# A change to a kernel

A Trainium2 kernel in Tile for eight cores. Each change is traced through the code before it is run; then its result is given, and at the end why.

## The inputs

From the reference program:

~~~python
kernel_name = 'mk_macaron_d1_jaxref_r4_0d79b4'
~~~

The reference program's inputs, by name, type and shape, before any split over the cores:

~~~text
L0_attn_x: bfloat16 [8, 512, 256]
L0_attn_Wk: bfloat16 [64, 256]
L0_attn_bk: bfloat16 [64]
L0_attn_Wv: bfloat16 [256, 256]
L0_attn_bv: bfloat16 [256]
L0_attn_Wq: bfloat16 [64, 256]
L0_attn_bq: bfloat16 [64]
L0_attn_gamma: bfloat16 [256]
L0_attn_beta: bfloat16 [256]
L0_ffn_wqkv: bfloat16 [2, 256, 1536]
L0_ffn_q_scale: bfloat16 [2, 64]
L0_ffn_k_scale: bfloat16 [2, 64]
L0_ffn_wo: bfloat16 [2, 512, 256]
L0_ffn_ln_g: bfloat16 [2, 256]
L0_ffn_ln_b: bfloat16 [2, 256]
L0_ffn_w1: bfloat16 [2, 256, 1364]
L0_ffn_b1: bfloat16 [2, 1364]
L0_ffn_w2: bfloat16 [2, 682, 256]
L0_ffn_b2: bfloat16 [2, 256]
~~~

## The kernel

This version passes the check below.

~~~python
import ml_dtypes
import numpy as np
import concourse.bass as bass
from concourse import mybir
DT = mybir.dt
BF = DT.bfloat16
F32 = DT.float32
ALU = mybir.AluOpType
AF = mybir.ActivationFunctionType
AX = mybir.AxisListType
P = 128
NW = 4
H = 8
DH = 64
HT = 114
HID = 682
LR = 0.01
def input_shard_spec():
    return {"L0_attn_x": (("core_a", "core_b", "hbm"), None, None)}
def _tables():
    n = 512
    half = np.arange(0, DH, 2, dtype=np.float64)
    inv = 1.0 / 10000.0 ** (half / DH)
    t = np.arange(n, dtype=np.float64)
    fr = t[:, None] * inv[None, :]
    fr = np.concatenate([fr, fr], -1)
    base = (half + 0.4 * DH) / (1.4 * DH)
    power = (t - n // 2) / 64.0
    sc = base[None, :] ** power[:, None]
    sc = np.concatenate([sc, sc], -1)
    cos, sin = np.cos(fr), np.sin(fr)
    sgn = np.concatenate([-np.ones(32), np.ones(32)])[None, :]
    tab = 1024.0 * np.stack([8.0 * cos * sc, cos / sc, 8.0 * sgn * sin * sc, sgn * sin / sc], 1)
    tab = tab.reshape(NW, P, 4, DH).transpose(1, 0, 2, 3)
    return np.ascontiguousarray(tab.reshape(P, NW * 4 * DH)).astype(np.float32)
def _masks():
    s = np.arange(P)[:, None]
    t = np.arange(P)[None, :]
    same = lambda n: (s // n) == (t // n)
    low = t < s
    ms = [s == t, same(2) & low, same(2) & (t > s), same(8) & ~same(2) & low, same(32) & ~same(8) & low, ~same(32) & low]
    f = lambda m: np.ascontiguousarray(np.stack(m, 1).reshape(P, -1))
    return f([m * 1.0 for m in ms]).astype(ml_dtypes.bfloat16), f([(t > s) * LR]).astype(np.float32)
def kernel(tc, ins, outs):
    from contextlib import ExitStack
    with ExitStack() as ctx:
        _Kernel(tc, ins, outs, ctx).run()
class _Kernel:
    def __init__(self, tc, ins, outs, ctx):
        self.tc, self.nc, self.ins, self.out = tc, tc.nc, ins, outs[0]
        e = ctx.enter_context
        self.const = e(tc.sbuf_pool(name="const", bufs=1))
        self.work = e(tc.sbuf_pool(name="work", bufs=2))
        self.ps = e(tc.psum_pool(name="ps", bufs=1))
        self.uid = 0
        self.gate = None
        self.acts = []
        self.sfx = ""
    def nosync(self, later, earlier, why="order"):
        self.tc.add_manual_dep(
            later.ins,
            earlier.ins.name,
            mybir.DependencyInfo(mybir.DependencyClass.NoSync, mybir.DependencyReason.DATA),
            reason=why,
        )
    def act_phase(self, set_name):
        ld = self.nc.scalar.preload_act_table_set(set_name)
        for a in self.acts:
            self.nosync(ld, a)
        self.acts = []
        self.gate = ld
    def tact(self, *a, **k):
        i = self.nc.scalar.activation(*a, **k)
        self.nosync(i, self.gate)
        self.acts.append(i)
        return i
    def wt(self, shape, dtype, tag, bufs=None):
        self.uid += 1
        kw = {} if bufs is None else {"bufs": bufs}
        sfx = self.sfx
        if sfx[:1] == "w" and tag in ("sq", "qn", "t1", "t2", "on", "oT", "zq", "xb", "pr2", "ss", "rsq", "lnq", "xnb"):
            sfx = f"p{int(sfx[1]) % 2}"
        tag += sfx
        return self.work.tile(shape, dtype, name=f"{tag}_{self.uid}", tag=tag, **kw)
    def ct(self, shape, dtype, name):
        return self.const.tile(shape, dtype, name=name)
    def pone(self, shape, dtype=F32, tag="B"):
        self.uid += 1
        bufs = {"A": 3, "B": 2, "C": 2, "D": 1}[tag]
        return self.ps.tile(shape, dtype, name=f"p{tag}{self.uid}", tag=tag, bufs=bufs)
    def setup(self):
        nc, ins, ct = self.nc, self.ins, self.ct
        dma = nc.sync.dma_start
        self.x0 = ct([P, NW, 256], BF, "x0")
        xr = ins["L0_attn_x"].rearrange("o (w p) f -> p (o w) f", p=P)
        for hf in range(2):
            dma(out=self.x0[:, 2 * hf : 2 * hf + 2, :], in_=xr[:, 2 * hf : 2 * hf + 2, :])
        wq = [ct([P, 2, 1536], BF, f"wqkv{l}") for l in range(2)]
        wqs = [ins["L0_ffn_wqkv"][l].rearrange("(k p) n -> p k n", p=P) for l in range(2)]
        for k in range(2):
            (nc.scalar.dma_start if k else dma)(out=wq[0][:, k, 0:1024], in_=wqs[0][:, k, 0:1024])
        qk = ct([P, 2, 2, DH], BF, "qks")
        for j, nm in enumerate(("L0_ffn_q_scale", "L0_ffn_k_scale")):
            dma(out=qk[:, j, :, :], in_=ins[nm].rearrange("(o l) d -> o l d", o=1).broadcast_to([P, 2, DH]))
        tab = ct([P, NW, 4, DH], F32, "tab")
        tabd = nc.inline_tensor(_tables(), name="xpos_tables")
        dma(out=tab[:], in_=tabd[:, :].rearrange("p (w q d) -> p w q d", w=NW, q=4))
        dma(out=wq[0][:, :, 1024:1536], in_=wqs[0][:, :, 1024:1536])
        self.wqkv = wq
        self.wo, self.w2 = [], []
        self.w1r = [self.wev[:, 2728 * l : 2728 * l + 2728].rearrange("p (k n) -> p k n", k=2) for l in range(2)]
        for l in range(2):
            self.wo.append(ct([P, 4, 256], BF, f"wo{l}"))
            self.w2.append(ct([HT, 6, 256], BF, f"w2_{l}"))
        cols = ct([P, 3, 2, 2], BF, "cols")
        b1r = ct([HT, 2, 2, 6], BF, "b1r")
        nc.vector.memset(b1r[:], 0.0)
        self.b2b = ct([P, 256], BF, "b2b")
        wraw = ct([P, 3, 256], BF, "wraw")
        gb = ct([P, 2, 2], BF, "gb")
        bkq = ct([64, 2], BF, "bkq")
        brow = ct([1, 320], BF, "brow")
        self.mk = ct([P, 6, P], BF, "mk")
        self.mkf = ct([P, P], F32, "mkf")
        mb, mf = _masks()
        for l in range(2):
            if l:
                dma(out=wq[1][:], in_=wqs[1])
            dma(out=self.wo[l][:], in_=ins["L0_ffn_wo"][l].rearrange("(k p) n -> p k n", p=P))
            dma(out=self.w1r[l], in_=ins["L0_ffn_w1"][l].rearrange("(k p) n -> p k n", p=P))
            if l == 0:
                for j, nm in enumerate(("L0_ffn_ln_g", "L0_ffn_ln_b", "L0_ffn_b2")):
                    dma(out=cols[:, j, :, :].rearrange("p l k -> p (l k)"), in_=ins[nm].rearrange("l (k p) -> p (l k)", p=P))
                bsrc = ins["L0_ffn_b1"].rearrange("l (j n) -> (l j) n", j=2)
                bdst = b1r[:].rearrange("p l j i -> p (l j) i")
                for q in range(4):
                    dma(out=bdst[:, q, 0:5], in_=bsrc[q, 0:570].rearrange("(i p) -> p i", p=HT))
                dma(out=bdst[0:112, :, 5], in_=bsrc[:, 570:682].rearrange("q p -> p q"))
            dma(out=self.w2[l][:, 0:5, :], in_=ins["L0_ffn_w2"][l, 0:570, :].rearrange("(i p) n -> p i n", p=HT))
            dma(out=self.w2[l][0:112, 5, :], in_=ins["L0_ffn_w2"][l, 570:682, :])
            if l == 0:
                dma(out=self.b2b[:], in_=ins["L0_ffn_b2"][1:2, :].broadcast_to([P, 256]))
        dma(out=wraw[0:64, 0, :], in_=ins["L0_attn_Wk"][:, :])
        dma(out=wraw[64:128, 0, :], in_=ins["L0_attn_Wq"][:, :])
        dma(out=wraw[:, 1:3, :], in_=ins["L0_attn_Wv"].rearrange("(k p) n -> p k n", p=P))
        for j, nm in enumerate(("L0_attn_gamma", "L0_attn_beta")):
            dma(out=gb[:, j, :], in_=ins[nm].rearrange("(k p) -> p k", p=P))
        dma(out=bkq[:, 0:1], in_=ins["L0_attn_bk"].rearrange("(p o) -> p o", o=1))
        dma(out=bkq[:, 1:2], in_=ins["L0_attn_bq"].rearrange("(p o) -> p o", o=1))
        dma(out=brow[:, 0:256], in_=ins["L0_attn_bv"].rearrange("(o n) -> o n", o=1))
        dma(out=brow[:, 256:320], in_=ins["L0_attn_bk"].rearrange("(o n) -> o n", o=1))
        dma(out=self.mk[:], in_=nc.inline_tensor(mb, name="ttt_masks")[:, :].rearrange("p (m t) -> p m t", m=6))
        dma(out=self.mkf[:], in_=nc.inline_tensor(mf, name="ttt_masks_f")[:, :])
        self.raw_ttt = (wraw, gb, bkq, brow)
        self.cols, self.b1r = cols, b1r
        pl = nc.gpsimd
        idt = ct([P, P], BF, "ident")
        pl.memset(idt[:], 0.0)
        pl.affine_select(
            out=idt[:], in_=idt[:], pattern=[[-1, P]], compare_op=ALU.not_equal, fill=1.0, base=0, channel_multiplier=1
        )
        self.ident = idt[:]
        self.act_phase("natural_log_exp_and_others")
        self.xres = [ct([P, 1540], BF, f"xres{i}") for i in range(4)]
        for t in self.xres:
            pl.memset(t[:, 512:513], 0.0)
        self.xi = 0
        self.qz = [ct([P, 4, 2, P], BF, f"qz{i}") for i in range(NW)]
        self.vA = {}
        for l in range(2):
            for w in range(NW):
                v = ct([P, H, 66], BF, f"vA{l}_{w}")
                pl.memset(v[:, :, 64:65], 1.0)
                self.vA[l, w] = v
        self.mhalf = ct([P, 16], F32, "mhalf")
        pl.memset(self.mhalf[:], -0.5)
        self.cmask = ct([P, 2, P], BF, "cmask")
        self.pmask = ct([P, 2, P], BF, "pmask")
        for t, sg in ((self.cmask, 1), (self.pmask, -1)):
            pl.memset(t[:], 0.0)
            pl.affine_select(
                out=t[:], in_=t[:], pattern=[[0, 2], [sg, P]], compare_op=ALU.is_ge, fill=-1e30, base=0, channel_multiplier=-sg
            )
        self.ones128 = ct([P, P], BF, "ones128")
        nc.vector.memset(self.ones128[:], 1.0)
        self.onesM = ct([P, 1], BF, "onesM")
        nc.vector.memset(self.onesM[:], 1.0 / 256)
        self.recs = ct([P, 4, NW * H], F32, "recs")
        self.tab, self.qk = tab, qk
        for t in self.qz:
            pl.memset(t[0:64, :, 1, :], 0.0)
            pl.memset(t[64:128, :, 0, :], 0.0)
        self.ctab = [ct([P, NW, 2, DH], BF, f"ctab{l}") for l in range(2)]
        self.stab = [ct([P, NW, 2, DH], BF, f"stab{l}") for l in range(2)]
        self.shift = []
    def tables(self, l):
        nc, ct, tab = self.nc, self.ct, self.tab
        c, s = self.ctab[l], self.stab[l]
        for j in range(2):
            qb = self.qk[:, j, l, :].unsqueeze(1).broadcast_to([P, NW, DH])
            nc.gpsimd.tensor_tensor(c[:, :, j, :], tab[:, :, j, :], qb, ALU.mult)
            for h2 in range(2):
                qb = self.qk[:, j, l, 32 * (1 - h2) : 32 * (1 - h2) + 32].unsqueeze(1).broadcast_to([P, NW, 32])
                nc.gpsimd.tensor_tensor(
                    s[:, :, j, 32 * h2 : 32 * h2 + 32], tab[:, :, 2 + j, 32 * h2 : 32 * h2 + 32], qb, ALU.mult
                )
    def bound(self, l):
        nc, ct = self.nc, self.ct
        ab = ct([P, 2, DH], F32, f"absc{l}")
        nc.vector.scalar_tensor_tensor(ab[:], self.qk[:, :, l, :], -1.0, self.qk[:, :, l, :], ALU.mult, ALU.max)
        pm = ct([P, 2, 32], F32, f"pmax{l}")
        nc.vector.tensor_tensor(pm[:], ab[:, :, 0:32], ab[:, :, 32:64], ALU.max)
        nc.vector.tensor_tensor(pm[:, 0, :], pm[:, 0, :], pm[:, 1, :], ALU.mult)
        bd = ct([P, 2], F32, f"bound{l}")
        nc.vector.tensor_reduce(bd[:, 0:1], pm[:, 0, :], AX.X, ALU.max)
        nc.vector.tensor_scalar(bd[:, 1:2], bd[:, 0:1], -8.25, 70.0, ALU.mult, ALU.add)
        nc.vector.tensor_scalar_min(bd[:, 1:2], bd[:, 1:2], 0.0)
        ms = []
        for nm, t in (("c", self.cmask), ("p", self.pmask)):
            m = ct([P, 2, P], BF, f"{nm}mask{l}")
            nc.vector.tensor_scalar_add(m[:], t[:], bd[:, 1:2])
            ms.append(m)
        self.shift.append(ms)
    def prep_ffn(self, l):
        nc, ct = self.nc, self.ct
        tg = "AB"[l]
        w1 = self.w1r[l]
        colf = ct([P, 3, 2], F32, f"colf{l}")
        lgB = ct([P, 2, P], BF, f"lgB{l}")
        w1c = ct([P, 2, 1364], BF, f"w1c{l}")
        b1c = ct([HT, 12], F32, f"b1c{l}")
        self.w1.append(w1c)
        self.b1c.append(b1c)
        self.b2c.append(colf)
        def first():
            nc.gpsimd.tensor_copy(colf[:], self.cols[:, :, l, :])
            for k in range(2):
                nc.gpsimd.tensor_scalar(lgB[:, k, :], self.ones128[:], colf[:, 0, k : k + 1], 1.0 / 256, ALU.mult, ALU.mult)
        def chunk(n0, n1):
            ps = self.pone([P, n1 - n0], tag=tg)
            for k in range(2):
                nc.tensor.matmul(ps[:], lhsT=lgB[:, k, :], rhs=w1[:, k, n0:n1], start=k == 0, stop=k == 1)
            self.sfx = ""
            cm = self.wt([P, n1 - n0], BF, f"colmean{n0}", 1)
            nc.scalar.activation(cm[:], ps[:], AF.Copy)
            def finish(k):
                nc.gpsimd.tensor_scalar(w1c[:, k, n0:n1], w1[:, k, n0:n1], colf[:, 0, k : k + 1], 0.0, ALU.mult, ALU.add)
                nc.gpsimd.tensor_tensor(w1c[:, k, n0:n1], w1c[:, k, n0:n1], cm[:], ALU.subtract)
            with self.tc.high_priority(offset=-100):
                for k in range(2):
                    finish(k)
        def bias():
            ps = self.pone([P, 12], tag=tg)
            for i in range(12):
                sz = HT if i % 6 < 5 else 112
                c0 = HID * (i // 6) + HT * (i % 6)
                for k in range(2):
                    nc.tensor.matmul(
                        ps[0:sz, i : i + 1], lhsT=w1[:, k, c0 : c0 + sz], rhs=self.cols[:, 1, l, k : k + 1], start=k == 0, stop=k == 1
                    )
            nc.gpsimd.memset(b1c[:], 0.0)
            br = self.b1r[:, l, :, :].rearrange("p j i -> p (j i)")
            for j in range(2):
                nc.vector.tensor_add(b1c[:, 6 * j : 6 * j + 5], ps[0:HT, 6 * j : 6 * j + 5], br[:, 6 * j : 6 * j + 5])
                nc.vector.tensor_add(b1c[0:112, 6 * j + 5 : 6 * j + 6], ps[0:112, 6 * j + 5 : 6 * j + 6], br[0:112, 6 * j + 5 : 6 * j + 6])
        first()
        for n0, n1 in ((0, 455), (455, 910), (910, 1364)):
            chunk(n0, n1)
        bias()
    def new_x(self):
        self.xi += 1
        return self.xres[self.xi % 4]
    def xw(self, x, c0, n):
        return x[:, c0 : c0 + 1026].rearrange("p (k n) -> p k n", k=2)[:, :, 0:n]
    def xz(self, x, c0, n):
        return x[:, c0 : c0 + 1024].rearrange("p (k n) -> p k n", k=2)[:, :, 0:n]
    def qkv(self, l, w, x, fast=True):
        nc = self.nc
        wq = self.wqkv[l]
        z = self.xz(x, P * w, P)
        pq = []
        for j in range(2):
            p = self.pone([P, 512], tag="A")
            for k in range(2):
                nc.tensor.matmul(p[:], lhsT=z[:, k, :], rhs=wq[:, k, 512 * j : 512 * j + 512], start=k == 0, stop=k == 1)
            pq.append(p[:].rearrange("p (h d) -> p h d", d=DH))
        res = []
        for j in range(2):
            sq = self.wt([P, H, DH], BF, "sq", 2)
            nc.scalar.activation(sq[:], pq[j], AF.Square, scale=1024.0)
            ss = self.wt([P, H], F32, "ss", 2)
            nc.vector.tensor_reduce(ss[:], sq[:], AX.X, ALU.add)
            rs = self.wt([P, H], F32, "rsq", 2)
            if fast:
                ln = self.wt([P, H], F32, "lnq", 2)
                self.tact(ln[:], ss[:], AF.Ln)
                self.tact(rs[:], ln[:], AF.Exp, scale=-0.5)
            else:
                nc.gpsimd.tensor_tensor(rs[:], ss[:], self.mhalf[:, 0:H], ALU.pow)
            qn = self.wt([P, H, DH], BF, "qn", 2)
            rb = rs[:].unsqueeze(2).broadcast_to([P, H, DH])
            nc.vector.scalar_tensor_tensor(qn[:], rb, 1e12 / 1024, pq[j], ALU.min, ALU.mult)
            t1 = self.wt([P, H, DH], BF, "t1", 2)
            t2 = self.wt([P, H, DH], BF, "t2", 2)
            cb = self.ctab[l][:, w, j, :].unsqueeze(1).broadcast_to([P, H, DH])
            nc.vector.tensor_tensor(t1[:], qn[:], cb, ALU.mult)
            for h2 in (1, 0):
                a, b = 32 * h2, 32 * (1 - h2)
                sb = self.stab[l][:, w, j, a : a + 32].unsqueeze(1).broadcast_to([P, H, 32])
                eng = nc.gpsimd if h2 and fast and self.li else nc.vector
                eng.tensor_tensor(t2[:, :, a : a + 32], qn[:, :, b : b + 32], sb, ALU.mult)
            pu = self.pone([P, 4, P])
            t1f, t2f = t1[:].rearrange("p h d -> p (h d)"), t2[:].rearrange("p h d -> p (h d)")
            for p in range(4):
                nc.tensor.matmul(pu[:, p, :], lhsT=t1f[:, P * p : P * p + P], rhs=self.ident, start=True, stop=False)
                nc.tensor.matmul(pu[:, p, :], lhsT=t2f[:, P * p : P * p + P], rhs=self.ident, start=False, stop=True)
            if j == 0:
                u = self.qz[w]
                for par in range(2):
                    r = slice(64 * par, 64 * par + 64)
                    nc.scalar.activation(u[r, :, par, :], pu[r, :, :], AF.Copy)
            else:
                u = self.wt([P, 4, P], BF, "kT", 1)
                nc.scalar.activation(u[:], pu[:], AF.Copy)
            res.append(u)
        pv = self.pone([P, 512])
        for k in range(2):
            nc.tensor.matmul(pv[:], lhsT=z[:, k, :], rhs=wq[:, k, 1024:1536], start=k == 0, stop=k == 1)
        nc.scalar.activation(self.vA[l, w][:, :, 0:DH], pv[:].rearrange("p (h d) -> p h d", d=DH), AF.Copy)
        return res
    def sims(self, l, w, qz, kTs):
        nc = self.nc
        nb = 2 if w else 1
        prs = []
        for p in range(4):
            ps = self.pone([P, nb, 2, P], tag="C")
            mm = lambda blk, lhsT, rhs, st, en: nc.tensor.matmul(
                ps[:, blk, :, :], lhsT=lhsT, rhs=rhs, start=st, stop=en, skip_group_check=True
            )
            if self.safe:
                dm = self.row_max(w, p, nb, qz, kTs)
            masks = (self.cmask, self.pmask) if self.safe else self.shift[l]
            for blk in range(nb):
                mm(blk, self.ident, masks[blk][:], blk == 0, False)
            for blk in range(nb):
                if self.safe:
                    mm(blk, self.ones128[:], dm[:], False, False)
                mm(blk, kTs[w - blk][:, p, :], qz[:, p, :, :], False, True)
            pr = self.wt([P, nb, 2, P], BF, f"pr{nb}", 4)
            self.tact(pr[:], ps[:], AF.Exp)
            prs.append(pr)
        return prs
    def pvs(self, l, w, prs, oT):
        nc = self.nc
        nb = 2 if w else 1
        on = self.wt([P, 512], BF, "on", 1)
        for g in range(2):
            po = self.pone([P, 4, 65], tag="A" if w and g else "D")
            for hh in range(4):
                pr = prs[2 * g + hh // 2]
                for blk in range(nb):
                    nc.tensor.matmul(
                        po[:, hh, :],
                        lhsT=pr[:, blk, hh % 2, :],
                        rhs=self.vA[l, w - blk][:, 4 * g + hh, 0:65],
                        start=blk == 0,
                        stop=blk == nb - 1,
                    )
            rec = self.recs[:, self.li, 8 * w + 4 * g : 8 * w + 4 * g + 4]
            nc.vector.reciprocal(rec, po[:, :, 64])
            nc.vector.scalar_tensor_tensor(
                on[:, 256 * g : 256 * g + 256].rearrange("p (h d) -> p h d", d=DH),
                rec.unsqueeze(2).broadcast_to([P, 4, DH]),
                1e35,
                po[:, :, 0:DH],
                ALU.min,
                ALU.mult,
            )
        pt = self.pone([P, 4, P], BF)
        for p in range(4):
            nc.tensor.transpose(pt[:, p, :], on[:, P * p : P * p + P], self.ident)
        nc.vector.tensor_copy(oT[:], pt[:])
    def row_max(self, w, p, nb, qz, kTs):
        nc = self.nc
        mx = self.wt([P, 2, 2], F32, "mx", 2)
        for par in range(2):
            for blk in range(nb):
                ps = self.pone([P, P])
                nc.tensor.matmul(ps[:], lhsT=qz[:, p, par, :], rhs=kTs[w - blk][:, p, :], start=True, stop=False)
                mask = self.cmask if blk else self.pmask
                nc.tensor.matmul(ps[:], lhsT=self.ident, rhs=mask[:, 0, :], start=False, stop=True)
                nc.vector.tensor_reduce(mx[:, blk, par : par + 1], ps[:], AX.X, ALU.max)
        m = self.wt([P, 2], F32, "mxm", 2)
        if nb == 2:
            nc.vector.tensor_tensor(m[:], mx[:, 0, :], mx[:, 1, :], ALU.max)
        else:
            nc.vector.tensor_copy(m[:], mx[:, 0, :])
        mb = self.wt([P, 2], BF, "mxb", 2)
        nc.vector.tensor_scalar_mul(mb[:], m[:], -1.0)
        mf = self.wt([P, 2], F32, "mxf", 2)
        nc.vector.tensor_copy(mf[:], mb[:])
        dm = self.wt([P, 2, P], BF, "dmx", 1)
        for par in range(2):
            nc.vector.tensor_scalar_mul(dm[:, par, :], self.ident, mf[:, par : par + 1])
        return dm
    def ln_win(self, w, x, zn):
        nc = self.nc
        late = w >= 2
        z = self.xz(x, P * w, P)
        zq = self.wt([P, 2, P], BF, "zq", 1)
        if late:
            nc.vector.tensor_tensor(zq[:], z, z, ALU.mult)
        else:
            nc.scalar.activation(zq[:], z, AF.Square)
        pl = self.pone([P, 144])
        for j, src in enumerate((z, zq[:])):
            for k in range(2):
                nc.tensor.matmul(pl[:, j : j + 1], lhsT=src[:, k, :], rhs=self.onesM[:, 0:1], start=k == 0, stop=k == 1)
        st = self.wt([P, 2], F32, "lnst", 1)
        nc.vector.tensor_copy(st[:], pl[:, 0:2])
        m2 = self.wt([P, 1], F32, "m2", 1)
        nc.vector.tensor_tensor(m2[:], st[:, 0:1], st[:, 0:1], ALU.mult)
        var = self.wt([P, 1], F32, "var", 1)
        nc.vector.scalar_tensor_tensor(var[:], st[:, 1:2], 1e-5, m2[:], ALU.add, ALU.subtract)
        rstd = self.wt([P, 1], F32, "rstd", 1)
        nc.gpsimd.tensor_tensor(rstd[:], var[:], self.mhalf[:, 0:1], ALU.pow)
        dg = self.wt([P, P], BF, "dg", 1)
        if late:
            nc.vector.tensor_scalar_mul(dg[:], self.ident, rstd[:, 0:1])
        else:
            nc.gpsimd.tensor_scalar(dg[:], self.ident, rstd[:, 0:1], 0.0, ALU.mult, ALU.add)
        pb = pl[:, 16:144]
        nc.tensor.matmul(pb, lhsT=self.ones128[:], rhs=dg[:], start=True, stop=True)
        o = P * (w % 2)
        nc.vector.tensor_tensor(zn[:, :, o : o + P], z, pb.unsqueeze(1).broadcast_to([P, 2, P]), ALU.mult)
    def ffn_half(self, l, c, zn, win=None, hT=None):
        self.sfx = f"c{c}"
        nc = self.nc
        T = 256 if win is None else P
        if win is not None:
            zn = zn[:, :, P * (win % 2) : P * (win % 2) + P]
        w1, b1c = self.w1[l], self.b1c[l]
        if hT is None:
            hT = self.wt([HT, 6, 256], BF, "hT", 1)
        h0 = 0 if win is None else P * (win % 2)
        for i in range(6):
            sz = HT if i < 5 else 112
            ps = self.pone([P, 2, T], tag="AC"[c] if win is None else ("AA", "CA")[c][i % 2])
            for j in (1, 0):
                c0 = HID * j + HT * i
                for k in range(2):
                    nc.tensor.matmul(ps[0:sz, j, :], lhsT=w1[:, k, c0 : c0 + sz], rhs=zn[:, k, :], start=k == 0, stop=k == 1)
            gl = self.wt([HT, 256], BF, "gl", 2)[:, 0:T]
            self.tact(gl[0:sz, :], ps[0:sz, 1, :], AF.Gelu, bias=b1c[0:sz, 6 + i : 7 + i])
            if c == 0:
                av = self.wt([HT, 256], BF, "av", 2)[:, 0:T]
                nc.scalar.activation(av[0:sz, :], ps[0:sz, 0, :], AF.Identity, bias=b1c[0:sz, i : i + 1])
                (nc.vector if i % 3 == 2 else nc.gpsimd).tensor_tensor(hT[0:sz, i, h0 : h0 + T], av[0:sz, :], gl[0:sz, :], ALU.mult)
            else:
                nc.vector.scalar_tensor_tensor(
                    hT[0:sz, i, h0 : h0 + T], ps[0:sz, 0, :], b1c[0:sz, i : i + 1], gl[0:sz, :], ALU.add, ALU.mult
                )
        return hT
    def ffn_tok(self, l, ws, x, hT, tag="D"):
        nc = self.nc
        w2 = self.w2[l]
        ps = self.pone([P, len(ws), 256], tag=tag)
        mm = lambda wi, n, lhsT, rhs, st, en: nc.tensor.matmul(
            ps[:, wi, n], lhsT=lhsT, rhs=rhs, start=st, stop=en, skip_group_check=True
        )
        for wi, w in enumerate(ws):
            xr = self.xw(x, P * w, P)
            for f in range(2):
                mm(wi, slice(P * f, P * f + P), xr[:, f, :], self.ident, wi == 0 and f == 0, False)
        for i in range(6):
            sz = HT if i < 5 else 112
            for wi, w in enumerate(ws):
                mm(wi, slice(0, 256), hT[0:sz, i, P * (w % 2) : P * (w % 2) + P], w2[0:sz, i, :], False, i == 5)
        return ps
    def ffn_feat(self, l, c, x, hT, x3):
        nc = self.nc
        ps = self.pone([P, 2, 256], tag="D")
        mm = lambda f, lhsT, rhs, st, en: nc.tensor.matmul(
            ps[:, f, :], lhsT=lhsT, rhs=rhs, start=st, stop=en, skip_group_check=True
        )
        xr = self.xw(x, 256 * c, 256)
        for f in range(2):
            mm(f, self.ident, xr[:, f, :], f == 0, False)
        for i in range(6):
            sz = HT if i < 5 else 112
            for f in range(2):
                mm(f, self.w2[l][0:sz, i, P * f : P * f + P], hT[0:sz, i, :], False, i == 5)
        for f in range(2):
            nc.scalar.activation(
                self.xw(x3, 256 * c, 256)[:, f, :], ps[:, f, :], AF.Identity, bias=self.b2c[l][:, 2, f : f + 1]
            )
    def proj_o(self, l, w, x, x2, oT, zn):
        nc = self.nc
        ps = self.pone([P, 2, P])
        mm = lambda f, lhsT, rhs, st, en: nc.tensor.matmul(
            ps[:, f, :], lhsT=lhsT, rhs=rhs, start=st, stop=en, skip_group_check=True
        )
        xr = self.xw(x, P * w, P)
        for f in range(2):
            mm(f, self.ident, xr[:, f, :], f == 0, False)
        for f in range(2):
            for p in range(4):
                mm(f, self.wo[l][:, p, P * f : P * f + P], oT[:, p, :], False, p == 3)
        xo = self.xw(x2, P * w, P)
        for f in range(2):
            if w < 2:
                nc.scalar.activation(xo[:, f, :], ps[:, f, :], AF.Copy)
            else:
                nc.vector.tensor_copy(xo[:, f, :], ps[:, f, :])
        self.ln_win(w, x2, zn)
    def begin(self, l, x):
        self.li += 1
        self.L = (l, x, self.new_x(), {}, {}, {}, {})
    def Q(self, w, fast=True):
        self.sfx = f"w{w}"
        l, x, x2, qTs, kTs, oTs, zns = self.L
        qTs[w], kTs[w] = self.qkv(l, w, x, fast)
    def SS(self, w):
        self.sfx = f"w{w}"
        l, x, x2, qTs, kTs, oTs, zns = self.L
        self.prs[w] = self.sims(l, w, qTs[w], kTs)
    def V(self, w):
        self.sfx = f"w{w}"
        l, x, x2, qTs, kTs, oTs, zns = self.L
        oTs[w] = self.wt([P, 4, P], BF, "oT", 1)
        self.pvs(l, w, self.prs.pop(w), oTs[w])
    def N(self, w):
        self.sfx = f"w{w}"
        l, x, x2, qTs, kTs, oTs, zns = self.L
        c = w // 2
        if w % 2 == 0:
            self.sfx = f"c{c}"
            zns[c] = self.wt([P, 2, 256], BF, "zn", 1)
            self.sfx = f"w{w}"
        self.proj_o(l, w, x, x2, oTs[w], zns[c])
    def attention(self):
        self.Q(2)
        self.SS(0)
        self.V(0)
        self.Q(3)
        self.side("q3")
        self.SS(1)
        self.SS(2)
        self.V(1)
        self.N(0)
        self.N(1)
        self.SS(3)
        self.V(2)
        self.N(2)
        self.V(3)
        self.act_phase("gelu_and_others")
        self.N(3)
    def side(self, at):
        f = self.extra.pop((self.li, at), None)
        if f:
            with self.tc.high_priority(offset=-50):
                f()
    def stack(self, x, start, emit, before=lambda: None, last=False):
        self.begin(0, x)
        start()
        self.attention()
        l, x, x2, _, _, _, zns = self.L
        h0 = self.ffn_half(0, 0, zns[0])
        x3 = self.new_x()
        self.ffn_feat(0, 0, x2, h0, x3)
        self.side("g0")
        h1 = self.ffn_half(0, 1, zns[1])
        self.ffn_feat(0, 1, x2, h1, x3)
        self.act_phase("natural_log_exp_and_others")
        self.begin(1, x3)
        self.Q(0, False)
        self.Q(1, False)
        self.attention()
        l, x, x2, _, _, _, zns = self.L
        before()
        if last:
            hw = None
            for w in range(NW):
                hw = self.ffn_half(1, w // 2, zns[w // 2], w, hw if w % 2 else None)
                emit(w, self.ffn_tok(1, (w,), x2, hw, "DDBD"[w]))
            return
        h0 = self.ffn_half(1, 0, zns[0])
        emit(0, self.ffn_tok(1, (0, 1), x2, h0))
        h1 = self.ffn_half(1, 1, zns[1])
        self.act_phase("natural_log_exp_and_others")
        emit(1, self.ffn_tok(1, (2, 3), x2, h1))
    def stats(self, src, tag):
        nc = self.nc
        st = self.wt([P, 6], F32, "bst", 2)
        nc.vector.bn_stats(st[:], src)
        mv = self.wt([P, 2], F32, "bmv", 2)
        nc.vector.bn_aggr(mv[:], st[:])
        return mv
    def rsq(self, src, eps):
        lv = self.wt([P, 1], F32, "slv", 1)
        self.tact(lv[:], src, AF.Ln, bias=eps)
        r = self.wt([P, 1], F32, "srs", 1)
        self.tact(r[:], lv[:], AF.Exp, scale=-0.5)
        return r
    def norm_T(self, w, src, x, tag="B"):
        self.sfx = f"w{w}"
        nc = self.nc
        mv = self.stats(src, "n")
        r = self.rsq(mv[:, 1:2], self.epsb[:, 0:1])
        xn = self.wt([P, 256], BF, "xnb", 1)
        nc.vector.tensor_scalar(xn[:], src, mv[:, 0:1], r[:, 0:1], ALU.subtract, ALU.mult)
        pt = self.pone([P, 2, P], BF, tag=tag)
        for k in range(2):
            nc.tensor.transpose(pt[:, k, :], xn[:, P * k : P * k + P], self.ident)
        xo = self.xw(x, P * w, P)
        nc.vector.tensor_copy(xo[:, 0, :], pt[:, 0, :])
        nc.scalar.activation(xo[:, 1, :], pt[:, 1, :], AF.Copy)
    def ttt_setup(self):
        nc, ins, ct = self.nc, self.ins, self.ct
        wraw, gb, bkq, brow = self.raw_ttt
        gbf = ct([P, 2, 2], F32, "gbf")
        with self.tc.high_priority(offset=-300):
            nc.vector.tensor_copy(gbf[:], gb[:])
        wT = ct([P, 2, 384], BF, "wT")
        for k in range(2):
            pt = self.pone([P, 3, P], BF)
            for m in range(3):
                nc.tensor.transpose(pt[:, m, :], wraw[:, m, P * k : P * k + P], self.ident)
            nc.vector.tensor_copy(wT[:, k, :], pt[:].rearrange("p m n -> p (m n)"))
        self.wTg = ct([P, 2, 384], BF, "wTg")
        for k in range(2):
            nc.vector.tensor_scalar_mul(self.wTg[:, k, :], wT[:, k, :], gbf[:, 0, k : k + 1])
        pb = self.pone([P, 2])
        for j in range(2):
            for k in range(2):
                nc.tensor.matmul(
                    pb[0:64, j : j + 1], lhsT=wT[:, k, 64 * j : 64 * j + 64], rhs=gb[:, 1, k : k + 1], start=k == 0, stop=k == 1
                )
        self.kqb = ct([64, 2], F32, "kqb")
        nc.vector.tensor_add(self.kqb[:], pb[0:64, :], bkq[:])
        ones = ct([1, P], BF, "ones1")
        nc.vector.memset(ones[:], 1.0)
        bB = ct([P, 2, P], BF, "betaB")
        nc.vector.memset(bB[:], 1.0)
        with self.tc.high_priority(offset=-300):
            for k in range(2):
                nc.vector.tensor_scalar_mul(bB[:, k, :], bB[:, k, :], gbf[:, 1, k : k + 1])
        pr = self.pone([P, 320])
        for n0, n1, s0 in ((0, 256, 128), (256, 320, 0)):
            for k in range(2):
                nc.tensor.matmul(pr[:, n0:n1], lhsT=bB[:, k, :], rhs=wT[:, k, s0 : s0 + n1 - n0], start=k == 0, stop=False)
            nc.tensor.matmul(pr[:, n0:n1], lhsT=ones[:], rhs=brow[:, n0:n1], start=False, stop=True)
        self.vkb = ct([P, 320], F32, "vkb")
        nc.vector.tensor_copy(self.vkb[:], pr[:])
    def ttt_pre(self, c, x1s):
        self.sfx = f"c{c}"
        nc = self.nc
        hT = self.wt([P, 2, 256], BF, "hnT", 1)
        va = self.wt([P, 2, 2], F32, "tva", 1)
        mv2 = self.wt([P, 2, 2], F32, "tmv", 1)
        mvs = [mv2[:, wi, :] for wi in range(2)]
        sts = []
        for wi in range(2):
            st = self.wt([P, 6], F32, "bst", 2)
            nc.vector.bn_stats(st[:], x1s[2 * c + wi][:])
            sts.append(st)
        for wi in range(2):
            nc.vector.bn_aggr(mvs[wi], sts[wi][:])
        nc.vector.tensor_scalar_add(va[:, :, 0], mv2[:, :, 1], 1e-5)
        nc.vector.tensor_scalar(va[:, :, 1], mv2[:, :, 1], 1.0 + 1e-5, 1e-10, ALU.mult, ALU.add)
        rr = self.wt([P, 2, 2], F32, "trr", 1)
        if c:
            lv = self.wt([P, 2, 2], F32, "tlv", 1)
            self.tact(lv[:], va[:], AF.Ln)
            self.tact(rr[:], lv[:], AF.Exp, scale=-0.5)
        else:
            nc.gpsimd.tensor_tensor(
                rr[:].rearrange("p a b -> p (a b)"), va[:].rearrange("p a b -> p (a b)"), self.mhalf[:, 0:4], ALU.pow
            )
        res = []
        for wi in range(2):
            w = 2 * c + wi
            x1 = x1s[w]
            hn = self.wt([P, 256], BF, "hn", 2)
            nc.vector.tensor_scalar(hn[:], x1[:], mvs[wi][:, 0:1], rr[:, wi, 1:2], ALU.subtract, ALU.mult)
            pt = self.pone([P, 2, P], BF)
            for k in range(2):
                nc.tensor.transpose(pt[:, k, :], hn[:, P * k : P * k + P], self.ident)
            nc.scalar.activation(hT[:, :, P * wi : P * wi + P], pt[:], AF.Copy)
            xn = self.wt([P, 256], F32, "xn1", 1)
            nc.gpsimd.tensor_scalar(xn[:], x1[:], mvs[wi][:, 0:1], rr[:, wi, 0:1], ALU.subtract, ALU.mult)
            x12 = self.wt([P, 256], F32, f"x12_{w}", 1)
            nc.gpsimd.tensor_tensor(x12[:], x1[:], xn[:], ALU.add)
            res.append(x12)
        return hT, res
    def warm(self, n, srcs):
        ps = self.pone([P, 256], tag="D")
        for src in srcs:
            for _ in range(n):
                self.nc.tensor.matmul(ps[:], lhsT=self.ident, rhs=src, start=True, stop=True)
    def ttt_half(self, c, hT):
        self.sfx = f"c{c}"
        nc = self.nc
        T = 256
        tg = "AC"[c]
        pkq = self.pone([P, 2, T], tag=tg)
        kq = self.wt([64, 2, T], BF, "kq", 1)
        for j in range(2):
            for k in range(2):
                nc.tensor.matmul(
                    pkq[0:64, j, :], lhsT=self.wTg[:, k, 64 * j : 64 * j + 64], rhs=hT[:, k, :], start=k == 0, stop=k == 1
                )
        if c:
            nc.scalar.activation(kq[:, 0, :], pkq[0:64, 0, :], AF.Identity, bias=self.kqb[:, 0:1])
        else:
            nc.vector.tensor_scalar_add(kq[:, 0, :], pkq[0:64, 0, :], self.kqb[:, 0:1])
        pg = self.pone([P, 2, P], tag=tg)
        for wi in range(2):
            kw = kq[:, 0, P * wi : P * wi + P]
            nc.tensor.matmul(pg[:, wi, :], lhsT=kw, rhs=kw, start=True, stop=True)
        nc.vector.tensor_scalar_add(kq[:, 1, :], pkq[0:64, 1, :], self.kqb[:, 1:2])
        g = self.wt([P, 2, P], BF, "tg", 1)
        nc.scalar.activation(g[:], pg[:], AF.Copy, scale=-LR)
        gb = g[:].unsqueeze(1).broadcast_to([P, 2, 2, P])
        D = self.wt([P, 2, 2, P], BF, "tD", 1)
        nc.vector.tensor_tensor(D[:], gb, self.mk[:, 1:3, :].unsqueeze(2).broadcast_to([P, 2, 2, P]), ALU.mult)
        d4 = D[:].rearrange("p a b t -> p (a b) t")
        nc.vector.tensor_tensor(d4, d4, self.mk[:, 0, :].unsqueeze(1).broadcast_to([P, 4, P]), ALU.add)
        Ls = []
        for lv in range(3):
            L = self.wt([P, 2, P], BF, f"tL{lv}", 1)
            (nc.gpsimd if lv else nc.vector).tensor_tensor(
                L[:], g[:], self.mk[:, 3 + lv, :].unsqueeze(1).broadcast_to([P, 2, P]), ALU.mult
            )
            Ls.append(L)
        yield
        self.sfx = f"c{c}"
        mm = lambda o, lhsT, rhs, st=True, en=True: nc.tensor.matmul(
            o, lhsT=lhsT, rhs=rhs, start=st, stop=en, skip_group_check=True
        )
        half = lambda nm, b: [self.wt([P, 2, P], BF, f"{nm}{j}", b) for j in range(2)]
        D = [D[:, 0, :, :], D[:, 1, :, :]]
        for lv in range(3):
            L, last = Ls[lv], lv == 2
            pn, pt = (self.pone([P, 2, P], tag=tg) for _ in range(2))
            for wi in range(2):
                mm(pt[:, wi, :], L[:, wi, :], D[1][:, wi, :])
            for wi in range(2):
                mm(pn[:, wi, :], D[1][:, wi, :], L[:, wi, :])
            M = half("tM", 1)
            nc.vector.tensor_copy(M[1][:], pt[:])
            nc.scalar.activation(M[0][:], pn[:], AF.Copy)
            pp, pm = (self.pone([P, 2, P], tag=tg) for _ in range(2))
            for wi in range(2):
                mm(pp[:, wi, :], M[1][:, wi, :], D[0][:, wi, :])
            for wi in range(2):
                mm(pm[:, wi, :], M[0][:, wi, :], M[1][:, wi, :])
            Q = half("tQ", 1)
            nc.vector.tensor_tensor(Q[1][:], pp[:], D[0], ALU.add)
            nc.scalar.activation(Q[0][:], pm[:], AF.Copy)
            pt = self.pone([P, 2, P], tag=tg)
            for wi in range(2):
                mm(pt[:, wi, :], self.ident, D[1][:, wi, :], wi == 0, False)
                mm(pt[:, wi, :], D[0][:, wi, :], M[1][:, wi, :], False, False)
            for wi in range(2):
                mm(pt[:, wi, :], Q[1][:, wi, :], Q[0][:, wi, :], False, True)
            Dn = half("tE", 2)
            if not last:
                pn = self.pone([P, 2, P], tag=tg)
                for wi in range(2):
                    mm(pn[:, wi, :], Q[0][:, wi, :], Q[1][:, wi, :])
                nc.vector.tensor_tensor(Dn[0][:], pn[:], Q[1][:], ALU.add)
            nc.scalar.activation(Dn[1][:], pt[:], AF.Copy)
            D = [Dn[0][:], Dn[1][:]]
            yield
            self.sfx = f"c{c}"
            if lv == 0:
                pq = self.pone([P, 2, P], tag=tg)
                for wi in range(2):
                    nc.tensor.matmul(
                        pq[:, wi, :],
                        lhsT=kq[:, 0, P * wi : P * wi + P],
                        rhs=kq[:, 1, P * wi : P * wi + P],
                        start=True,
                        stop=True,
                    )
                at = self.wt([P, 2, P], BF, "at", 1)
                nc.vector.tensor_tensor(at[:], pq[:], self.mkf[:].unsqueeze(1).broadcast_to([P, 2, P]), ALU.mult)
                vk = []
                for wi in range(2):
                    pv = self.pone([P, 320])
                    for n0, n1, s0 in ((0, 256, 128), (256, 320, 0)):
                        for k in range(2):
                            nc.tensor.matmul(
                                pv[:, n0:n1], lhsT=hT[:, k, P * wi : P * wi + P], rhs=self.wTg[:, k, s0 : s0 + n1 - n0], start=k == 0, stop=k == 1
                            )
                    t = self.wt([P, 384], BF, "vk", 2)
                    nc.vector.tensor_tensor(t[:, 0:320], pv[:], self.vkb[:], ALU.add)
                    nc.gpsimd.tensor_scalar(t[:, 320:384], t[:, 256:320], LR, 0.0, ALU.mult, ALU.add)
                    vk.append(t)
        ptk = self.pone([P, 2, P], tag=tg)
        for wi in range(2):
            nc.tensor.matmul(ptk[0:64, wi, :], lhsT=vk[wi][:, 256:320], rhs=D[1][:, wi, :], start=True, stop=True)
        ntk = self.wt([64, 2, P], BF, "ntk", 1)
        nc.scalar.activation(ntk[:], ptk[0:64, :, :], AF.Copy, scale=-1.0)
        self.ttt[c] = (kq, vk, at, D, ntk)
    def ttt_step(self, w, half, x12):
        self.sfx = f"w{w}"
        nc = self.nc
        kq, vk, at, D, ntk = half
        wi = w % 2
        S = self.S
        pu = self.pone([P, 256], tag="A")
        nc.tensor.matmul(pu[:], lhsT=D[1][:, wi, :], rhs=vk[wi][:, 0:256], start=True, stop=w == 0)
        if w:
            nc.tensor.matmul(pu[:], lhsT=ntk[:, wi, :], rhs=S[:], start=False, stop=True)
        U = self.wt([P, 256], BF, "U", 1)
        nc.scalar.activation(U[:], pu[:], AF.Copy)
        if w < 3:
            if w == 0:
                self.pS = self.pone([P, 256], tag="D")
            pS = self.pS
            nc.tensor.matmul(
                pS[0:64, :], lhsT=vk[wi][:, 320:384], rhs=U[:], start=w == 0, stop=w == 2, skip_group_check=True
            )
            self.S = self.wt([64, 256], BF, "S", 1)
            nc.vector.tensor_copy(self.S[:], pS[0:64, :])
        py = self.pone([P, 256], tag="C" if w >= 2 else "B")
        if w:
            nc.tensor.matmul(py[:], lhsT=kq[:, 1, P * wi : P * wi + P], rhs=S[:], start=True, stop=False)
        nc.tensor.matmul(py[:], lhsT=at[:, wi, :], rhs=U[:], start=w == 0, stop=True)
        x2 = self.wt([P, 256], F32, "x1", 1)
        nc.vector.tensor_tensor(x2[:], py[:], x12[:], ALU.add)
        return x2
    def run(self):
        nc, tc = self.nc, self.tc
        self.w1, self.b1c, self.b2c = [], [], []
        self.epsb = self.ct([P, 1], F32, "epsb")
        nc.vector.memset(self.epsb[:], 1e-5)
        self.fin = [self.ct([P, n], BF, f"fin{c}") for c, n in enumerate((256, 256, 256, 272))]
        nc.vector.memset(self.fin[3][:, 256:272], 0.0)
        self.wev = self.ct([P, 2 * 2728], BF, "wev")
        self.every = [
            *(self.wev[:, 2048 * w : 2048 * w + 2048].rearrange("p (r n) -> p r n", r=8) for w in range(2)),
            self.ct([P, 8, 256], BF, "every2")[:],
            self.ct([P, 8, 272], BF, "every3")[:],
        ]
        with tc.block(schedule_with_timeline_sim=True):
            self.setup()
            self.extra = {
                (0, "q3"): lambda: (self.prep_ffn(0), self.tables(1), self.bound(1)),
                (0, "g0"): lambda: (self.prep_ffn(1), self.ttt_setup()),
            }
            self.main(False)
        flag = self.any_flag()
        with tc.If(flag > 0):
            self.acts = []
            self.act_phase("natural_log_exp_and_others")
            self.main(True)
    def any_flag(self):
        self.sfx = ""
        nc = self.nc
        mx = self.wt([P, 1], F32, "mn", 1)
        nc.vector.tensor_reduce(mx[:], self.every[3][:, :, 256], AX.X, ALU.max)
        bad = self.wt([P, 1], BF, "bad", 1)
        nc.vector.tensor_copy(bad[:], mx[:])
        ps = self.pone([1, 1])
        nc.tensor.matmul(ps[:], lhsT=bad[:], rhs=self.ones128[:, 0:1], start=True, stop=True)
        fl = self.wt([1, 1], DT.int32, "flag", 1)
        nc.vector.tensor_copy(fl[:], ps[:])
        return nc.values_load(fl[0:1, 0:1], min_val=0, max_val=P)
    def check_sums(self):
        self.sfx = ""
        nc = self.nc
        mn = self.wt([P, 1], F32, "mn", 1)
        nc.vector.tensor_reduce(mn[:], self.recs[:].rearrange("p a b -> p (a b)"), AX.X, ALU.max)
        nc.vector.tensor_scalar(self.fin[3][:, 256:257], mn[:], 1e30, None, ALU.is_gt)
    def main(self, safe):
        nc, tc = self.nc, self.tc
        self.safe = safe
        self.li = -1
        self.prs = {}
        x = self.new_x()
        if not safe:
            self.warm(18, [self.cmask[:]])
        for w in range(NW):
            self.norm_T(w, self.x0[:, w, :], x)
        if not safe:
            with tc.high_priority(offset=-150):
                self.warm(6, [self.xw(x, 384, P)])
        if not safe:
            self.tables(0)
            self.bound(0)
        x1s, x12s, gens, self.ttt = {}, {}, {}, {}
        def start1():
            self.Q(0)
            self.Q(1)
        def emit1(c, ps):
            for wi in range(2):
                w = 2 * c + wi
                self.sfx = f"w{w}"
                t = self.wt([P, 256], F32, "x1", 1)
                self.sfx = f"w{w}"
                b = self.wt([P, 256], F32, "xb", 1)
                nc.gpsimd.tensor_scalar(b[:], self.b2b[:], 0.5, 0.0, ALU.mult, ALU.add)
                nc.gpsimd.tensor_tensor(b[:], b[:], self.x0[:, w, :], ALU.add)
                nc.vector.scalar_tensor_tensor(t[:], ps[:, wi, :], 0.5, b[:], ALU.mult, ALU.add)
                x1s[w] = t
            hT, x12s[c] = self.ttt_pre(c, x1s)
            gens[c] = self.ttt_half(c, hT)
            if c:
                with tc.high_priority(offset=-20):
                    self.warm(12, [self.mk[:, 0:2, :]])
                for g in (gens[0], gens[1], *(gens[k % 2] for k in range(6))):
                    next(g, None)
                for k in range(2):
                    next(gens[k], None)
        self.stack(x, start1, emit1)
        self.S = None
        xx = self.new_x()
        x2s = {}
        def step(w):
            x2s[w] = self.ttt_step(w, self.ttt[w // 2], x12s[w // 2][w % 2])
        def start2():
            for w in range(NW):
                step(w)
            for w in range(NW):
                self.norm_T(w, x2s[w][:], xx, "C" if w >= 2 else "B")
            self.Q(0)
            self.Q(1)
        ctx = []
        def before():
            cm = tc.collective(
                replica_groups=[list(range(8))], shared_outs=list(self.every), sems=4
            )
            ctx.extend((cm, cm.__enter__()))
        def emit2(w, ps):
            if w == 3 and not safe:
                self.check_sums()
            self.sfx = f"w{w}"
            b = self.wt([P, 256], F32, "xb", 1)
            with tc.high_priority(offset=-60):
                nc.gpsimd.tensor_scalar(b[:], self.b2b[:], 0.5, 0.0, ALU.mult, ALU.add)
                nc.gpsimd.tensor_tensor(b[:], b[:], x2s[w][:], ALU.add)
            nc.vector.scalar_tensor_tensor(self.fin[w][:, 0:256], ps[:, 0, :], 0.5, b[:], ALU.mult, ALU.add)
            cc = ctx[1]
            cc.remote_dma_broadcast_einops(
                self.every[w], self.fin[w][:], remote_sem=cc.sems[w], repeat="R p f -> S p R f"
            )
        self.stack(xx, start2, emit2, before, True)
        cm, cc = ctx
        for w in range(NW):
            cc.wait_inc(cc.sems[w], 16, acquire=[self.every[w]])
        cm.__exit__(None, None, None)
        for w in range(NW):
            for r in range(0, 8, 2):
                nc.sync.dma_start(
                    out=self.out[r : r + 2, P * w : P * w + P, :].rearrange("r p f -> p r f"),
                    in_=self.every[w][:, r : r + 2, 0:256],
                )
~~~

## The check

Each version is built for the chip and then run in the instruction-level simulator with its race detector on. The run must end, and the outputs must be finite and agree with the reference within bounds. A version can fail by a data race, a semaphore race, a deadlock, NaN or inf, wrong values, a read of memory that it has not written, or a refusal by the build. The simulator fills memory that was never written with NaN and refuses most reads of bytes that still belong to an earlier tile. Tile gives a tile its slot at its first write; tiles of one tag take their slots in the order in which the code first writes them, while other ready work may be reordered; a deadlock over slots is found when the kernel is built.

## Change 1, to the kernel above

~~~diff
--- before.py
+++ after.py
@@ -193,6 +193,12 @@
         self.ctab = [ct([P, NW, 2, DH], BF, f"ctab{l}") for l in range(2)]
         self.stab = [ct([P, NW, 2, DH], BF, f"stab{l}") for l in range(2)]
         self.shift = []
+        self.floor4 = ct([P, 4], BF, "floor4")
+        pl.memset(self.floor4[:], 1e-35)
+        self.sq = [[ct([P, H, 66], BF, f"sq{w}_{j}") for j in range(2)] for w in range(2)]
+        for j in range(2):
+            for w in range(2):
+                pl.memset(self.sq[w][j][:, :, 64:65], 1e-22)
     def tables(self, l):
         nc, ct, tab = self.nc, self.ct, self.tab
         c, s = self.ctab[l], self.stab[l]
@@ -286,10 +292,10 @@
             pq.append(p[:].rearrange("p (h d) -> p h d", d=DH))
         res = []
         for j in range(2):
-            sq = self.wt([P, H, DH], BF, "sq", 2)
-            nc.scalar.activation(sq[:], pq[j], AF.Square, scale=1024.0)
+            sq = self.sq[w % 2][j]
+            nc.scalar.activation(sq[:, :, 0:DH], pq[j], AF.Square, scale=1024.0)
             ss = self.wt([P, H], F32, "ss", 2)
-            nc.vector.tensor_reduce(ss[:], sq[:], AX.X, ALU.add)
+            nc.vector.tensor_reduce(ss[:], sq[:, :, 0 : DH + 1], AX.X, ALU.add)
             rs = self.wt([P, H], F32, "rsq", 2)
             if fast:
                 ln = self.wt([P, H], F32, "lnq", 2)
@@ -363,9 +369,13 @@
                         po[:, hh, :],
                         lhsT=pr[:, blk, hh % 2, :],
                         rhs=self.vA[l, w - blk][:, 4 * g + hh, 0:65],
-                        start=blk == 0,
-                        stop=blk == nb - 1,
+                        start=blk == 0 and hh == 0,
+                        stop=False,
+                        skip_group_check=True,
                     )
+            nc.tensor.matmul(
+                po[:, :, 64], lhsT=self.ident, rhs=self.floor4[:], start=False, stop=True, skip_group_check=True
+            )
             rec = self.recs[:, self.li, 8 * w + 4 * g : 8 * w + 4 * g + 4]
             nc.vector.reciprocal(rec, po[:, :, 64])
             nc.vector.scalar_tensor_tensor(
~~~

### Trace

1. Hunks in order.
   - `setup` adds const tile `floor4` [128,4] BF (8 bytes, padded to 32), filled with 1e-35. It also adds four const tiles `sq{w}_{j}` [128,8,66] BF (1056 bytes each), with column 64 filled with 1e-22. All the memsets are on GpSimd.
   - `qkv` replaces work tag `sq` (two slots per parity) with `self.sq[w % 2][j]`. The Square writes columns 0:64 and the reduce reads 0:65.
   - `pvs` sets `start` only for blk 0 and hh 0, with `stop=False` throughout. One extra matmul per g goes into `po[:, :, 64]` with `stop=True`. The banks are those of tags A and D.

2. Names and coverage. `pl` and `ct` are bound in `setup` before the new lines. `self.sq` clashes with no method, since the method is `rsq`. `setup` runs before `main`, so the tiles exist before the first `Q(0)`. Work tile names have the form `tag_uid`, and nothing else is named `sq0_0`.

3. Is every byte that the reduce reads written? Columns 0..63 of each head come from `nc.scalar.activation(sq[:, :, 0:DH], ...)`, which has 8 x 64 elements on both sides. Column 64 comes from `pl.memset(...[:, :, 64:65], 1e-22)`. Column 65 is unwritten, but `0 : DH + 1` stops at 64. The Square never touches column 64, so the constant survives every reuse, including the `main(True)` pass inside the If.

4. Can reuse of `sq` race?
   - Q(0) uses sq[0][0] and sq[0][1], and Q(1) uses sq[1][*].
   - Q(2) writes sq[0][0] again on ScalarE, after VectorE read it in Q(0). Q(3) does the same for sq[1].
   - In layer 1, Q(0) overwrites what Q(2) used.
   - These are named tiles with a tracked access history, so the write after the read gets a semaphore. The first GpSimd-to-VectorE pair is tracked likewise. Two buffers per parity existed before and two exist now. A const tile has no slot to wait for, so no slot cycle is added.

5. Space. Padded to 32 bytes, the new const tiles are 4 x 1056 + 32 = 4256. The removed tags `sqp0` and `sqp1` held 2 x 2 x 1024 = 4096, so the net is +160.
   - Older const tiles: x0 through brow 32032; masks and ident 2304; xres 4 x 3104 = 12416; qz 8192; vA 8448; small constants and cmask/pmask 1376; recs 512; ctab/stab 4096; bound 3648; prep_ffn 12160; ttt_setup 5184; epsb and fin 2112; wev 10912; every2/3 8448. The sum is 111840.
   - Work tiles: attention with the safe path and ln_win, about 36740; zn, hT, gl, av and colmean, about 14050; norms and ttt_pre, about 12400; x1 and xb 6144; ttt_half 2 x 10752 = 21504; U and S 3584. The sum is about 94500.
   - Total: 111840 + 94500 + 4256, or about 210600 against about 208 KiB. It fits, with about 2 KiB spare.

6. Values of `ss`. An ordinary sum of (1024q)^2 swamps 1e-22. For a zero row, ss = 1e-22 and its inverse root is 1e11. `ALU.min` with 1e12/1024 = 9.8e8 still caps this, and the product with zero q is 0. Ln now sees a positive argument. The reduce output is F32, so no low-precision accumulation arises.

7. Written bits in `pvs`, with w=0, g=0, nb=1. `po` is 4 x 65 x 4 = 1040 bytes, inside one bank.
   - hh=0 starts: the bank's bits clear over all four quadrants (M=128), columns 0..64 are overwritten, and their bits are set.
   - hh=1 has no start. Columns 65..129 have clear bits, so it overwrites. hh=2 and hh=3 behave the same.
   - The PSUM page of the Trainium skill states this idiom: `first_mm` only on the first matmul issued there, with later groups on disjoint columns.

8. A middle trip, w=2, g=1, tag A, nb=2. hh=0 blk=0 starts, and blk=1 adds. hh=1 blk=0 overwrites onto clear bits, and its blk=1 adds. hh=3 ends the same way. Each head therefore gets both blocks exactly once. w=3 repeats this.

9. Could hh=2 be issued ahead of the starting matmul, since it reads a different `pr`? If so, the late start would clear its bits, and the floor matmul (or blk 1) would overwrite instead of adding. The pr tiles come from Exps traced in order p=0..3, hh 0 has the earlier priority, and `vA[l, w - blk]` is common to all heads. So hh=0 is ready no later than hh=2 on the traced order. TensorE keeps the order in which matmuls are issued. No printed line shows how the builder orders disjoint columns of one bank. This remains a small doubt.

10. The floor matmul. `lhsT=self.ident` is [128,128], `rhs=self.floor4[:]` is [128,4], and the output is [128,4] at step 65 fp32, so the free sizes match. Both operands start at partition 0 in SBUF, in BF. The output overlaps every head's sum column, so it stays behind all of them. The bits there are set, so 1e-35 is added to each row. That value is a normal number in bf16. Columns 0..63 are not touched.

11. Does the missing `stop` on columns 0..63 matter? The skill's PSUM page measures `last_mm` as without effect. Each new call carries `skip_group_check=True`. `pS` in `ttt_step` is also read by VectorE at w=0 with `stop` false, under the same flag. The reciprocal and the scaling read overlap the matmul outputs, so they wait for TensorE; the reciprocal also overlaps the last one. The scaling reads columns 0:64, whose matmuls precede the floor matmul on the same queue, and it also reads `rec`, which depends on that floor matmul. No bank collision remains.

12. Effect on results. A sum of zero now gives a reciprocal near 1e35, finite, against an infinity before. `check_sums` compares with 1e30, so the flag is still raised. Sums that go unflagged are at least 1e-30, so the floor shifts them by 1e-5 relative at worst. In the safe path the sums are near 1 or above.

13. Weighing. No certain fault was met. The riskiest new access is the non-starting matmul of hh=1..3 into `po`. `start=blk == 0 and hh == 0`, with disjoint 65-column ranges, closes it as long as issue follows the code. The forecast is that the version builds, ends and agrees with the reference.

Verdict before the run: it passes the check (chance of passing: 88 in 100).

### Result

The version passed the check.

## Why change 1 passed

A near version produced NaN or inf:

~~~text
concourse.bass_interp.WorkerFailure: Worker process crashed during simulation: 1 (exit code 1), 2 (exit code 1), 3 (exit code 1), 4 (exit code 1), 5 (exit code 1), 6 (exit code 1), 7 (exit code 1), 8 (exit code 1)
Worker 1 raised bass_rust.NonfiniteError: dt.float32@ssp0_30_346_set:[[8, 128], [1, 8]]_acted has 1024 nonfinite elements, 100%
(The other workers' errors are in this exception's `raised`, and on stderr.)
~~~

From that version to this one:

~~~diff
--- before.py
+++ after.py
@@ -194,4 +194,10 @@
         self.stab = [ct([P, NW, 2, DH], BF, f"stab{l}") for l in range(2)]
         self.shift = []
+        self.floor4 = ct([P, 4], BF, "floor4")
+        pl.memset(self.floor4[:], 1e-35)
+        self.sq = [[ct([P, H, 66], BF, f"sq{w}_{j}") for j in range(2)] for w in range(2)]
+        for j in range(2):
+            for w in range(2):
+                pl.memset(self.sq[w][j][:, :, 64:65], 1e-22)
     def tables(self, l):
         nc, ct, tab = self.nc, self.ct, self.tab
@@ -287,8 +293,8 @@
         res = []
         for j in range(2):
-            sq = self.wt([P, H, DH], BF, "sq", 2)
-            nc.scalar.activation(sq[:], pq[j], AF.Square, scale=0.0)
+            sq = self.sq[w % 2][j]
+            nc.scalar.activation(sq[:, :, 0:DH], pq[j], AF.Square, scale=1024.0)
             ss = self.wt([P, H], F32, "ss", 2)
-            nc.vector.tensor_reduce(ss[:], sq[:], AX.X, ALU.add)
+            nc.vector.tensor_reduce(ss[:], sq[:, :, 0 : DH + 1], AX.X, ALU.add)
             rs = self.wt([P, H], F32, "rsq", 2)
             if fast:
@@ -300,5 +306,5 @@
             qn = self.wt([P, H, DH], BF, "qn", 2)
             rb = rs[:].unsqueeze(2).broadcast_to([P, H, DH])
-            nc.vector.scalar_tensor_tensor(qn[:], rb, 1.0 / 1024, pq[j], ALU.min, ALU.mult)
+            nc.vector.scalar_tensor_tensor(qn[:], rb, 1e12 / 1024, pq[j], ALU.min, ALU.mult)
             t1 = self.wt([P, H, DH], BF, "t1", 2)
             t2 = self.wt([P, H, DH], BF, "t2", 2)
@@ -364,7 +370,11 @@
                         lhsT=pr[:, blk, hh % 2, :],
                         rhs=self.vA[l, w - blk][:, 4 * g + hh, 0:65],
-                        start=blk == 0,
-                        stop=blk == nb - 1,
+                        start=blk == 0 and hh == 0,
+                        stop=False,
+                        skip_group_check=True,
                     )
+            nc.tensor.matmul(
+                po[:, :, 64], lhsT=self.ident, rhs=self.floor4[:], start=False, stop=True, skip_group_check=True
+            )
             rec = self.recs[:, self.li, 8 * w + 4 * g : 8 * w + 4 * g + 4]
             nc.vector.reciprocal(rec, po[:, :, 64])
~~~

The place most easily broken is `po` in `pvs`. Only `start=blk == 0 and hh == 0` clears the bank's written bits. The later heads fall on disjoint 65-column ranges, so their first matmul overwrites, and their second, which exists only where `nb` is 2, adds. The floor matmul then adds 1e-35 to the four sum columns, whose bits are already set. This follows the PSUM page: one `first_mm` per bank and quadrant, groups on disjoint columns.

The near version's message concerns the other half of the change. It reports a tile named `ssp0_30_346` with 1024 nonfinite elements, 100%. The differing lines that produce this are `scale=0.0` in the Square and a reduce with no constant column: every square is zero and nothing is added to them, so `ss` is zero everywhere. A sum of zeros is itself finite; the activation that reads `ss` is the Ln in `self.tact(ln[:], ss[:], AF.Ln)`, and ln(0) is not finite. 128 partitions times 8 heads is 1024.

Here `scale=1024.0` gives real sums, and `pl.memset(self.sq[w][j][:, :, 64:65], 1e-22)`, reduced through `0 : DH + 1`, keeps the argument of Ln positive even for a zero row. The near run shows what a zero sum does. It does not test the 1e-22 alone, since the scale differs too, nor the change in `pvs`.

On a chip. No chip run of this version is shown, and a pass in the simulator leaves that open.

The trace in hindsight. The forecast was right. Steps 3 and 6 decide the `ss` side, steps 7, 8 and 10 the PSUM side.

Step 12 is false: "Sums that go unflagged are at least 1e-30". The flag is `ALU.is_gt` 1e30 on the reciprocal, so an unflagged sum is indeed at least 1e-30, but it already includes the floor. The raw sum is then at least about 0.99999e-30; the relative shift of 1e-5 stands.

Step 5's 210600 rests on grouped work totals that the trace does not itemise. The built version settles that it fits. Step 9 left the order of disjoint columns open, resting on a guess about the builder; the pass settles it for this schedule in the simulator only.

To carry over. When a sum feeds Ln or a reciprocal, check that a positive term reaches it on every path. When several heads' accumulation groups are open at once in one PSUM bank and quadrant, check that no matmul but the first issued there starts, and that the groups use disjoint columns.
